# A change to a kernel

A Trainium2 kernel in raw Bass. Each change is traced through the code before it is run; then its result is given, and at the end why.

## The inputs

From the reference program:

~~~python
kernel_name = 'mk_conv_preact_d2_conv_nchw256_r4_df77d2'
~~~

The reference program's inputs, by name, type and shape:

~~~text
x: float32 [8, 64, 16, 16]
L0_conv_in_proj_w: float32 [324, 64]
L0_conv_conv_w: float32 [128, 4]
L0_conv_conv_b: float32 [128]
L0_conv_dt_bias: float32 [4]
L0_conv_A_log: float32 [4]
L0_conv_D: float32 [4]
L0_conv_norm_w: float32 [64]
L0_conv_out_proj_w: float32 [64, 128]
L0_conv_se_w1: float32 [16, 64]
L0_conv_se_b1: float32 [16]
L0_conv_se_w2: float32 [64, 16]
L0_conv_se_b2: float32 [64]
L1_conv_bn1_g: float32 [64]
L1_conv_bn1_b: float32 [64]
L1_conv_bn1_m: float32 [64]
L1_conv_bn1_v: float32 [64]
L1_conv_conv1_w: float32 [64, 64, 3, 3]
L1_conv_bn2_g: float32 [64]
L1_conv_bn2_b: float32 [64]
L1_conv_bn2_m: float32 [64]
L1_conv_bn2_v: float32 [64]
L1_conv_conv2_w: float32 [64, 64, 3, 3]
L1_conv_threshold: float32 [1]
~~~

## The kernel

This version passes the check below. Parts that the changes do not touch are left out, as marked.

~~~python
from contextlib import ExitStack
import numpy as np
import concourse.bass as bass
from concourse import mybir
ALU = mybir.AluOpType
ACT = mybir.ActivationFunctionType
AX = mybir.AxisListType
F32 = mybir.dt.float32
BF16 = mybir.dt.bfloat16
P = 128
BATCH, CH, SIDE = 8, 64, 16
TOK = SIDE * SIDE
HALF_B = BATCH // 2
COLS = HALF_B * TOK
BANK = 512
HEADS, HDIM, NST, TAPS = 4, 16, 32, 4
CHUNK = 64
TILES = BATCH * TOK // P
# ... lines 19 to 25 left out
EPS = 1e-5
MAGIC = 1.5 * 2.0 ** 23
LEVELS = 255.0
# ... lines 29 to 31 left out
V_CBX, V_CBB, V_CBC = 4, 9, 14
V_D, V_NW = 15, 16
V_G1, V_B1, V_M1, V_V1 = 17, 18, 19, 20
V_G2, V_B2, V_M2, V_V2 = 21, 22, 23, 24
V_SB1, V_SB2 = 25, 26
V_TH = 27
V_DTB, V_ALOG = 28, 32
V_PAIR = 36
V_N = 36 + P
K_ID, K_HALF, K_ROW, K_DELTA, K_SEL = 0, 128, 320, 384, 448
K_N = 480
L_1, L_2, L_3, L_N = 0, 64, 96, 128
A_XS, A_B, A_C, A_Z, A_DT = 0, 64, 96, 128, 192
A_TAP = 128
A_N = 208
B_Z0, B_X0, B_O1, B_O2, B_F1, B_F2 = 0, 64, 128, 192, 256, 288
B_N = 416
UP = TAPS - 1 + TOK
def build(nc, x, wa, cw, wb, vec, cst, c1n, c1t, c2t, out):
    with ExitStack() as ctx:
        def sb(name, shape, dt=F32):
            return ctx.enter_context(nc.sbuf_tensor(name, shape, dt))
        def sem(name):
            return ctx.enter_context(nc.semaphore(name))
        x_sb = sb("x_sb", [P, HALF_B, TOK])
        wa_sb = sb("wa_sb", [P, A_N])
        wb_sb = sb("wb_sb", [P, B_N])
        vc = sb("vc", [P, V_N])
        cs = sb("cs", [P, K_N])
        w1n = sb("w1n", [P, W33])
        w1t = sb("w1t", [P, W33])
        w2t = sb("w2t", [P, W33])
        ident = cs[:, K_ID:K_ID + P]
        pair = vc[:, V_PAIR:V_PAIR + P]
        half_ones = cs[:, K_HALF:K_HALF + P]
# ... lines 67 to 70 left out
        st = sb("st", [P, HALF_B, 6])
        mv = sb("mv", [P, HALF_B, 2])
        msq = sb("msq", [P, HALF_B])
# ... lines 74 to 94 left out
        onesq = sb("onesq", [P, P])
        upto = sb("upto", [P, P])
        after = sb("after", [P, P])
# ... lines 98 to 110 left out
        zbf = sb("zbf", [P, BANK], BF16)
        sz = sb("sz", [P, COLS])
        sg0 = sb("sg0", [P, COLS])
        g0 = sb("g0", [P, COLS])
        lxb = sb("lxb", [P, COLS])
        dtw = sb("dtw", [P, IH, HDIM])
        yd = sb("yd", [P, COLS])
        ydx = sb("ydx", [P, COLS])
# ... lines 119 to 134 stand in the diff
        res = sb("res", [P, HALF_B, TOK])
        onep = sb("onep", [P, HALF_B])
        a4 = sb("a4", [P, HALF_B])
        b4 = sb("b4", [P, HALF_B])
        qa = sb("qa", [P, HALF_B, TOK])
        qb = sb("qb", [P, HALF_B, TOK])
        qc = sb("qc", [P, HALF_B, TOK])
        x0_sb = qc[:, :, :].rearrange("p b t -> p (b t)")
        h1 = sb("h1", [P, HALF_B, PSIDE, PSIDE], BF16)
        h2 = sb("h2", [P, HALF_B, PSIDE, PSIDE], BF16)
        o_sb = sb("o_sb", [P, HALF_B, TOK])
        preload = sb("preload", [P, 1])
        wk1 = sb("wk1", [P, 9, CH], BF16)
        wk2 = sb("wk2", [P, 9, CH], BF16)
        wsum = sb("wsum", [P, 4])
        wjunk = sb("wjunk", [P, W33])
        wmv = sb("wmv", [P, 2, 2])
        aw = sb("aw", [P, 2])
        mxs = sb("mxs", [1, CH])
        mxr = sb("mxr", [1, 1])
        sc = sb("sc", [P, 64])
        bnp = sb("bnp", [P, 8])
# ... lines 157 to 163 stand in the diff
            sem(n) for n in ("ld_x0", "ld_x1", "ld_wa", "ld_cw", "ld_vec", "ld_cst", "ld_wb"))
# ... lines 165 to 172 stand in the diff
        ones_ready, cw_ready, tap_ready, zero_u = (sem(n) for n in ("ones_ready", "cw_ready", "tap_ready", "zero_u"))
        xs_proj, b_proj, c_proj, dt_proj, z_proj, z0_proj, x0_proj = (
            sem(n) for n in ("xs_proj", "b_proj", "c_proj", "dt_proj", "z_proj", "z0_proj", "x0_proj"))
        x_silu, b_silu, c_silu = (sem(n) for n in ("x_silu", "b_silu", "c_silu"))
        a_ready, dt_arg, dt_neg, dt_exp, dt_ready, da_ready, parts_ready = (
            sem(n) for n in ("a_ready", "dt_arg", "dt_neg", "dt_exp", "dt_ready", "da_ready", "parts_ready"))
        row_ready, rows_sb, sums_ready, lx_ready, dl_ready = (
            sem(n) for n in ("row_ready", "rows_sb", "sums_ready", "lx_ready", "dl_ready"))
        spread, scanned = sem("spread"), sem("scanned")
        silu_z, z0_silu, gate_sb, gated0 = sem("silu_z"), sem("z0_silu"), sem("gate_sb"), sem("gated0")
        g_half, g_ready, g_sb, m_ready = (sem(n) for n in ("g_half", "g_ready", "g_sb", "m_ready"))
        dt_wide, prefix_sums, lxb_ready, yd_zero, yd_ready, ydx_ready = (
            sem(n) for n in ("dt_wide", "prefix_sums", "lxb_ready", "yd_zero", "yd_ready", "ydx_ready"))
# ... lines 186 to 194 stand in the diff
            sem(n) for n in ("relu1", "h1_ready", "conv1", "relu2", "h2_ready", "conv2", "o_done"))
        a4_ready, aw_ready, mxr_ready, norm_ready, hard_ready, w_mm, w_copy, w_pool, w_act = (sem(n) for n in ("a4_ready", "aw_ready", "mxr_ready", "norm_ready", "hard_ready", "w_mm", "w_copy", "w_pool", "w_act"))
        std_ready, w_norm, w_int, wq_ready, bn_ready, norm_w_ready, abs_sum, act_sum, w_stats, bn1_ready = (
            sem(n) for n in ("std_ready", "w_norm", "w_int", "wq_ready", "bn_ready", "norm_w_ready", "abs_sum", "act_sum", "w_stats", "bn1_ready"))
        block = ctx.enter_context(nc.Block())
        tiles = [(j, b, k) for j in range(2) for b in range(2) for k in range(2)]
        def tile(j, b, k, h=0):
            return 8 * j + 4 * b + 2 * k + h
        def wide(ap, n):
            return ap.unsqueeze(2).broadcast_to([ap.shape[0], ap.shape[1], n])
        @block.sync
        def _(sp):
            sp.dma_start(x_sb[:, 0:2, :], x[:, 0:2, :]).then_inc(ld_x0, 16)
            sp.dma_start(vc[:, :], vec).then_inc(ld_vec, 16)
            sp.dma_start(wa_sb[:, :], wa).then_inc(ld_wa, 16)
            sp.dma_start(w2t[:, :], c2t).then_inc(ld_w2t, 16)
            sp.dma_start(w1t[:, :], c1t).then_inc(ld_w1t, 16)
# ... lines 212 to 218 left out
        def _(pe):
            mul = nc.tensor.matmul
            def pair_stats(bank, col, turn):
                o = ps[:, bank, col:col + 2 * HALF_B].rearrange("p (b e) -> p b e", e=2)
                pe.wait_ge(mv_ready, turn)
                mul(o, pair, mv[:, :, :], start=True, stop=False)
                pe.wait_ge(msq_ready, turn)
                mul(o[:, :, 1], pair, msq[:, :], start=False, stop=True).then_inc(gm_ready, 1)
            def keep_warm(count, bank=WARM):
                for _ in range(count):
                    mul(ps[:, bank, :], zbf[:, 0:P], zbf[:, :], start=True, stop=True)
# ... lines 230 to 238 left out
            for j in range(2):
                for b in range(2):
# ... lines 241 to 244 left out
                    for k in range(2):
                        col = HEADS * tile(j, b, k)
                        at = TAPS - 1 + P * k
# ... lines 248 to 251 left out
            def half(p):
                return slice(CH * p, CH * p + CH)
# ... lines 254 to 311 left out
            def inner_products(p, b):
                s = slice(64 * p + 32 * b, 64 * p + 32 * b + 32)
                for j in range(2):
                    for c in range(4):
                        k, c2 = divmod(c, 2)
                        t = slice(CHUNK * c, CHUNK * c + CHUNK)
                        col = CHUNK * (4 * j + 2 * k + p)
# ... lines 319 to 321 left out
            def x_to_tokens(j):
                pe.wait_ge(x_silu, j + 1)
                for b in range(2):
                    for k in range(2):
                        col = P * (2 * b + k)
                        last = nc.tensor.transpose(ps[:, XTB[j], col:col + P], xc[:, 2 * j + b, P * k:P * k + P], ident)
                last.then_inc(xt_ready, 1)
            def gate(bank, at, done):
                for h, j, p in halves:
                    last = mul(ps[half(p), bank[j], :], at[half(h), :], u[half(h), 2 * j:2 * j + 2, TAPS - 1:UP], start=True, stop=True,
                               tile_position=(CH * h, CH * p))
# ... lines 333 to 363 left out
                inner_products(0, b)
            for b in range(2):
                pe.wait_ge(g_half, b + 1)
                inner_products(1, b)
            pe.wait_ge(w_pool, 1)
            pe.wait_ge(w_stats, 2)
# ... lines 370 to 375 stand in the diff
                for q in range(4):
                    p, b = divmod(q, 2)
                    o = ps[32 * q:32 * q + 32, HB, :].rearrange("p (c j e) -> p c j e", j=2, e=CH)[:, :, j, :]
                    for c in (1, 2):
                        mul(o[:, c], bt[:, 2 * j, q, :], x2b[:, c - 1, 2 * j + b, p, :], start=(j == 0 and c == 1), stop=False)
            for j in range(2):
                for q in range(4):
                    p, b = divmod(q, 2)
                    o = ps[32 * q:32 * q + 32, HB, :].rearrange("p (c j e) -> p c j e", j=2, e=CH)[:, :, j, :]
# ... lines 385 to 389 left out
            def inside(j, b):
                for c2 in range(2):
                    s = half(c2)
                    for k in range(2):
                        for e in range(2):
                            for p in range(2):
                                for pr in range(2):
                                    q0 = 64 * p + 32 * pr
                                    i, head = tile(j, b, k, p), 2 * pr + e
                                    col = CHUNK * (2 * b + k)
                                    last = mul(ps[q0:q0 + 32, YA[j][c2], col:col + CHUNK], xdz[s, i, head, :, :], mm[s, i, head, :],
                                               start=(b, k, e) == (0, 0, 0), stop=(b, k, e) == (1, 1, 1), tile_position=(64 * c2, q0))
                return last
            pe.wait_ge(h_ready, 1)
            pe.wait_ge(scanned, 8)
            for j in range(2):
                for p in range(2):
                    for b in range(2):
                        q = 2 * p + b
                        s = slice(32 * q, 32 * q + 32)
                        for c in range(1, 4):
                            col = CHUNK * (4 * j + c)
# ... lines 412 to 487 stand in the diff
                    for far in range(2):
                        b = turn + 2 * far
                        for row in (0, CH):
                            col = CH - row if far else row
                            last = mul(ps[col:col + CH, CONV[turn] + far, 0:TOK], wk[row:row + CH, tap, :],
                                       src[row:row + CH, b, dy:dy + SIDE, dx:dx + SIDE], start=(tap == 0), stop=(tap == 8),
                                       tile_position=(row, col))
                return last
            pe.wait_ge(wq_ready, 1)
            for turn in range(2):
                pe.wait_ge(h1_ready, turn + 1)
                conv(turn, wk1, h1).then_inc(conv1, 1)
            pe.wait_ge(wq_ready, 2)
            for turn in range(2):
                pe.wait_ge(h2_ready, turn + 1)
                conv(turn, wk2, h2).then_inc(conv2, 1)
        @block.scalar
        def _(act):
            go = nc.scalar.activation
# ... lines 507 to 521 left out
            def spread_of(c, w):
# ... lines 523 to 526 left out
                go(wjunk[:, :], w[:, :], ACT.Square, scale=1.0 / W33 ** 0.5, bias=wsum[:, 2 + c:3 + c],
                   accum_out=wmv[:, c, 1:2]).then_inc(w_stats, 1)
# ... lines 529 to 553 left out
            for j in range(2):
                go(xc[:, 2 * j:2 * j + 2, :], ps[:, XS[j], :].rearrange("p (b t) -> p b t", b=2), ACT.Silu,
                   bias=vc[:, V_CBX:V_CBX + 1]).then_inc(x_silu, 1)
# ... lines 557 to 559 left out
            for j in range(2):
                go(sg0[:, BANK * j:BANK * j + BANK], ps[:, ZB[j], :], ACT.Silu).then_inc(z0_silu, 1)
            act.wait_ge(bt_ready, 1)
            go(bt[:, :, :, :].rearrange("p c q n -> p (c q n)"), ps[:, BTB, :], ACT.Copy).then_inc(bt_sb, 1)
            act.wait_ge(x0_proj, 1)
            for j in range(2):
                go(x0_sb[:, BANK * j:BANK * j + BANK], ps[:, ZB[j], :], ACT.Copy).then_inc(gate_sb, 1)
            g_by_b = gsb[:, :, :].rearrange("p (j b i) t -> p b j (i t)", j=2, b=2)
            for b in range(2):
                act.wait_ge(g_ready, b + 1)
                go(g_by_b[:, b], ps[:, GB[b], :].rearrange("p (j c) -> p j c", j=2), ACT.Copy).then_inc(g_sb, 1)
            act.wait_ge(w_mm, 3)
            go(sc[:, 12:15], ps[:, STAT, 96:99], ACT.Copy).then_inc(w_copy, 1)
            act.wait_ge(z_proj, 1)
            for j in range(2):
# ... lines 575 to 607 stand in the diff
                go(qc[:, bs, :], ps[:, CONV[turn]:CONV[turn] + 2, 0:TOK], ACT.Relu,
                   scale=bnp[:, 2:3], bias=bnp[:, 3:4]).then_inc(relu2, 1)
        @block.vector
        def _(dve):
            n = [0]
            def seal(ins):
                n[0] += 1
                ins.then_inc(dve_step, 1)
                dve.wait_ge(dve_step, n[0])
            vec_ = nc.vector
            ts, tt, stt = vec_.tensor_scalar, vec_.tensor_tensor, vec_.scalar_tensor_tensor
            def channel_stats(turn):
                for b in range(HALF_B):
                    last = vec_.bn_aggr(mv[:, b, :], st[:, b, :])
                last.then_inc(mv_ready, 1)
                dve.wait_ge(mv_ready, turn)
                tt(msq[:, :], mv[:, :, 0], mv[:, :, 0], ALU.mult).then_inc(msq_ready, 1)
            def group_stats(bank, col, turn):
                g = ps[:, bank, col:col + 2 * HALF_B].rearrange("p (b e) -> p b e", e=2)
                dve.wait_ge(gm_ready, turn)
                seal(vec_.tensor_copy(gmean[:, :], g[:, :, 0]))
                seal(stt(gvar[:, :], gmean[:, :], -1.0, gmean[:, :], ALU.mult, ALU.mult))
                stt(gvar[:, :], g[:, :, 1], EPS, gvar[:, :], ALU.add, ALU.add).then_inc(var_ready, 1)
# ... lines 631 to 637 stand in the diff
                dve.wait_ge(ld, 16)
                for b in (2 * m, 2 * m + 1):
                    last = vec_.bn_stats(st[:, b, :], x_sb[:, b, :])
            seal(last)
            channel_stats(1)
            group_stats(STAT, 0, 1)
# ... lines 644 to 646 left out
            for b in (0, 2):
                ts(u[:, b, TAPS - 1:UP], x_sb[:, b, :], rstd[:, b:b + 1], nbias[:, b:b + 1], ALU.mult, ALU.add).then_inc(u_dve, 1)
            dve.wait_ge(ld_wa, 16)
            dve.wait_ge(cw_ready, 1)
            tt(wtap[:, :, :], ps[:, CWB, :].rearrange("p (k c) -> p k c", k=TAPS),
               wa_sb[:, 0:A_TAP].unsqueeze(1).broadcast_to([P, TAPS, A_TAP]), ALU.mult).then_inc(tap_ready, 1)
# ... lines 653 to 676 left out
            def parts(step):
                for c2 in range(2):
# ... lines 679 to 681 left out
                    if step == 0:
                        ins = vec_.tensor_copy(damp[s, :, c2, 0, :], d)
                    elif step == 1:
                        ins = tt(r3, d, damp[s, :, c2, 0, :], ALU.subtract)
                    elif step == 2:
                        ins = vec_.tensor_copy(damp[s, :, c2, 1, :], r3)
                    else:
                        ins = tt(damp[s, :, c2, 2, :], r3, damp[s, :, c2, 1, :], ALU.subtract).then_inc(parts_ready, 1)
# ... lines 690 to 735 left out
            def blocks(j, b):
                i4 = slice(8 * j + 4 * b, 8 * j + 4 * b + 4)
                g = gsb[:, i4, :].unsqueeze(2).broadcast_to([P, 4, HEADS, CHUNK])
                tt(mm[:, i4, :, :], ell[:, j, :, b, :, :], g, ALU.mult).then_inc(m_ready, 1)
            def decayed(j):
                at = slice(BANK * j, BANK * j + BANK)
                later = lambda ap: ap.rearrange("p (b t) -> p b t", b=2)[:, :, CHUNK:TOK]
                dve.wait_ge(yi_ready, 2)
                tt(later(yd[:, at]), ps[:, YI[0]:YI[0] + 2, TOK * j + CHUNK:TOK * j + TOK], later(lxb[:, at]), ALU.mult).then_inc(yd_ready, 1)
                dve.wait_ge(yd_ready, j + 1)
                stt(ydx[:, at], xc[:, 2 * j:2 * j + 2, :].rearrange("p b t -> p (b t)"), vc[:, V_D:V_D + 1], yd[:, at],
                    ALU.mult, ALU.add).then_inc(ydx_ready, 1)
            def gated_y(j):
                at = slice(BANK * j, BANK * j + BANK)
                dve.wait_ge(ya_ready, j + 1)
                dve.wait_ge(ydx_ready, j + 1)
                by_chunk = "p (m c t) -> p m c t"
                a0 = YA[j][0]
                seal(tt(y1[:, at].rearrange(by_chunk, c=2, t=CHUNK),
# ... lines 755 to 787 stand in the diff
            decayed(0)
            dve.wait_ge(silu_z, 2)
# ... lines 790 to 823 stand in the diff
            dve.wait_ge(nbias_ready, 2)
# ... lines 825 to 830 stand in the diff
                return ts(qb[:, bs, :], qa[:, bs, :], 0.0, LEVELS, ALU.max, ALU.min)
# ... lines 832 to 843 stand in the diff
            seal(last)
            for turn, bs in enumerate(ROUNDS):
                dve.wait_ge(relu2, turn + 1)
                seal(ts(qb[:, bs, :], qc[:, bs, :], LEVELS, MAGIC, ALU.min, ALU.add))
# ... lines 848 to 858 stand in the diff
            n = [0]
            def seal(ins):
                n[0] += 1
                ins.then_inc(pool_step, 1)
                pool.wait_ge(pool_step, n[0])
            gp = nc.gpsimd
            gp.memset(onesq[:, :], 1.0).then_inc(ones_ready, 1)
            pool.wait_ge(ones_ready, 1)
            seal(gp.memset(mhalf[:, :], -0.5))
            seal(gp.memset(dam[:, :], 0.0))
            gp.memset(damp[:, :, :, :, :], 0.0).then_inc(zero_dam, 1)
            pool.wait_ge(zero_dam, 1)
            gp.memset(xdz[:, :, :, :, :], 0.0).then_inc(zero_xdz, 1)
# ... lines 872 to 878 stand in the diff
            pool.wait_ge(var_ready, 1)
            gp.tensor_tensor(rstd[:, :], gvar[:, :], mhalf[:, :], ALU.pow).then_inc(rstd_ready, 1)
            pool.wait_ge(rstd_ready, 1)
            pool.wait_ge(ld_cst, 16)
            gp.affine_select(upto[:, :], half_ones, [[1, P]], ALU.is_ge, 0.0, base=0, channel_multiplier=-1)
            gp.affine_select(after[:, :], half_ones, [[-1, P]], ALU.is_gt, 0.0, base=0, channel_multiplier=1)
            gp.affine_select(after2[:, :], onesq[:, :], [[-1, P]], ALU.is_gt, 0.0, base=0, channel_multiplier=1).then_inc(masks_ready, 1)
            pool.wait_ge(masks_ready, 1)
            gp.tensor_scalar(rsel[:, :], cs[:, K_ROW:K_ROW + CHUNK], 1.0, 0.0, ALU.mult, ALU.add).then_inc(sel_ready, 1)
            pool.wait_ge(sel_ready, 1)
            gp.tensor_scalar(sel[:, :, :].rearrange("p e (c s) -> p (e c) s", c=2), wide(cs[0:SELK, K_SEL:K_SEL + 2 * GRP], CHUNK),
                             1.0, 0.0, ALU.mult, ALU.add).then_inc(sel_ready, 1)
            pool.wait_ge(sel_ready, 2)
            gp.tensor_scalar(delta[:, :].rearrange("p (e t) -> p e t", t=CHUNK),
                             cs[:, K_DELTA:K_DELTA + CHUNK].unsqueeze(1).broadcast_to([P, 8, CHUNK]),
                             1.0, 0.0, ALU.mult, ALU.add).then_inc(delta_ready, 1)
            pool.wait_ge(delta_ready, 1)
            pool.wait_ge(dt_ready, 1)
            gp.tensor_scalar(dtw[:, :, :], wide(dtp[:, :], HDIM), 1.0, 0.0, ALU.mult, ALU.add).then_inc(dt_wide, 1)
# ... lines 898 to 908 stand in the diff
            pool.wait_ge(w_copy, 2)
            pool.wait_ge(w_stats, 2)
            seal(gp.tensor_tensor(sc[:, 1:2], sc[:, 1:2], sc[:, 34:35], ALU.pow))
            seal(gp.tensor_tensor(sc[:, 2:3], sc[:, 0:1], sc[:, 1:2], ALU.mult))
            gp.tensor_tensor(sc[:, 24:25], vc[:, V_TH:V_TH + 1], sc[:, 2:3], ALU.subtract).then_inc(norm_ready, 1)
            pool.wait_ge(hard_ready, 1)
            gp.tensor_scalar(sc[:, 9:11], wmv[:, :, 0], sc[:, 8:9], None, ALU.mult).then_inc(w_pool, 1)
            pool.wait_ge(w_pool, 1)
            seal(gp.tensor_scalar(bnp[:, 4:5], vc[:, V_V1:V_V1 + 1], EPS, None, ALU.add))
# ... lines 918 to 935 left out
            gp.tensor_scalar(sc[:, 16:18], sc[:, 6:8], sc[:, 8:9], None, ALU.mult).then_inc(w_pool, 1)
            pool.wait_ge(w_pool, 2)
            pool.wait_ge(gate_sb, 2)
            for m in range(2):
                at = slice(BANK * m, BANK * m + BANK)
                gp.tensor_tensor(g0[:, at], sg0[:, at], x0_sb[:, at], ALU.mult).then_inc(gated0, 1)
                pool.wait_ge(gated0, m + 1)
            pool.wait_ge(w_copy, 4)
            seal(gp.tensor_scalar(sc[:, 36:37], sc[:, 12:13], float(W33), -1.0, ALU.mult, ALU.add))
            seal(gp.tensor_tensor(sc[:, 36:37], sc[:, 36:37], sc[:, 34:35], ALU.pow))
            seal(gp.tensor_scalar(sc[:, 38:40], sc[:, 18:20], sc[:, 36:37], None, ALU.mult))
            seal(gp.tensor_tensor(sc[:, 38:40], sc[:, 38:40], sc[:, 32:34], ALU.pow))
# ... lines 948 to 960 stand in the diff
            pool.wait_ge(var_ready, 2)
            gp.tensor_tensor(rstd[:, :], gvar[:, :], mhalf[:, :], ALU.pow).then_inc(rstd_ready, 1)
def constants():
    c = np.zeros((P, K_N), np.float32)
    r = np.arange(P)
    c[:, K_ID:K_ID + P] = np.eye(P)
    c[:, K_HALF:K_HALF + P] = r[:, None] // 64 == r[None] // 64
    c[:, K_HALF + P:K_HALF + P + CH] = r[:, None] < 64
# ... lines 969 to 980 left out
def kernel(x, L0_conv_in_proj_w, L0_conv_conv_w, L0_conv_conv_b, L0_conv_dt_bias, L0_conv_A_log, L0_conv_D, L0_conv_norm_w,
# ... lines 982 to 991 left out
    for h in range(2):
# ... lines 993 to 997 left out
        for j in range(2):
            at = A_DT + 8 * j + 4 * (h ^ j)
# ... lines 1000 to 1008 left out
    for col, s, rep in ((V_CBX, slice(0, 64), 2), (V_CBB, slice(64, 96), 4), (V_CBC, slice(96, 128), 4)):
        vec[:, col] = np.tile(cb[s], rep)
    vec[:, V_D] = np.tile(np.repeat(np.asarray(L0_conv_D), HDIM), 2)
    for col, a in ((V_NW, L0_conv_norm_w), (V_G1, L1_conv_bn1_g), (V_B1, L1_conv_bn1_b), (V_M1, L1_conv_bn1_m),
                   (V_V1, L1_conv_bn1_v), (V_G2, L1_conv_bn2_g), (V_B2, L1_conv_bn2_b), (V_M2, L1_conv_bn2_m),
                   (V_V2, L1_conv_bn2_v), (V_SB2, L0_conv_se_b2)):
        vec[:, col] = np.tile(np.asarray(a), 2)
    vec[0:32, V_SB1] = np.tile(np.asarray(L0_conv_se_b1), 2)
# ... lines 1017 to 1036 left out
~~~

## The check

Each version is built for the chip and then run in the instruction-level simulator with its race detector on. The run must end, and the outputs must be finite and agree with the reference within bounds. A version can fail by a data race, a semaphore race, a deadlock, NaN or inf, wrong values, a read of memory that it has not written, or a refusal by the build. The simulator fills memory that was never written with NaN and refuses most reads of bytes that still belong to an earlier tile.

## Change 1, to the kernel above

~~~diff
--- before.py
+++ after.py
@@ -119,16 +119,21 @@
         y1 = sb("y1", [P, COLS])
         yg = sb("yg", [P, COLS])
         ysq = sb("ysq", [P, COLS])
-        ms = sb("ms", [P, TILES])
-        sd = sb("sd", [P, TILES])
         r0 = sb("r0", [P, TILES])
         rt = sb("rt", [P, TILES])
         rr = sb("rr", [P, TILES])
-        on = sb("on", [P, TILES, CH])
-        wo2 = sb("wo2", [P, 2, P])
+        yn = sb("yn", [P, COLS])
+        wo2 = sb("wo2", [P, CH])
+        epsc = sb("epsc", [1, 8])
+        ysum = sb("ysum", [P, HALF_B])
+        osq = sb("osq", [P, HALF_B])
+        oxs = sb("oxs", [P, HALF_B])
+        mom = sb("mom", [P, HALF_B, 2])
+        mt = sb("mt", [P, HALF_B])
+        junk_a = sb("junk_a", [P, TOK])
+        junk_v = sb("junk_v", [P, TOK])
         g0s = sb("g0s", [P, HALF_B])
         s4 = sb("s4", [P, HALF_B])
-        ones = sb("ones", [P, 1])
         f1 = sb("f1", [32, HALF_B])
         sg = sb("sg", [P, HALF_B])
         x1 = sb("x1", [P, HALF_B, TOK])
@@ -157,7 +162,7 @@
         ps = ctx.enter_context(nc.psum_tensor("ps", [P, 8, BANK], F32))
         XS, BC, DTB, STAT, WARM, CWB = (0, 1), (2, 3), 4, 7, 6, 0
         LXB, SPREAD, GB, ZB, XTB, BTB = (5, 6), (5, 6), (2, 3), (2, 3), (0, 1), 4
-        HB, YI, YA, OUT_T, SSQ, PO = 4, (5, 6), ((0, 1), (2, 3)), (5, 6), (0, 2), (4, 7)
+        HB, YI, YA, SSQ, RB, PO = 4, (5, 6), ((0, 1), (2, 3)), (0, 2), (5, 6), (4, 7)
         SE, CONV = (0, 1), (2, 5)
         ROUNDS = (slice(0, 4, 2), slice(1, 4, 2))
         ld_x0, ld_x1, ld_wa, ld_cw, ld_vec, ld_cst, ld_wb = (
@@ -165,8 +170,8 @@
         ld_w1n, ld_w1t, ld_w2t = (sem(n) for n in ("ld_w1n", "ld_w1t", "ld_w2t"))
         st_out = sem("st_out")
         dve_step, pool_step = sem("dve_step"), sem("pool_step")
-        zero_bf, zero_dam, zero_xdz, zero_conv, masks_ready = (
-            sem(n) for n in ("zero_bf", "zero_dam", "zero_xdz", "zero_conv", "masks_ready"))
+        zero_bf, zero_dam, zero_xdz, zero_conv, zero_eps, masks_ready = (
+            sem(n) for n in ("zero_bf", "zero_dam", "zero_xdz", "zero_conv", "zero_eps", "masks_ready"))
         sel_ready, delta_ready = sem("sel_ready"), sem("delta_ready")
         mv_ready, msq_ready, gm_ready, var_ready, rstd_ready, nbias_ready, u_dve, u_act = (
             sem(n) for n in ("mv_ready", "msq_ready", "gm_ready", "var_ready", "rstd_ready", "nbias_ready", "u_dve", "u_act"))
@@ -186,9 +191,10 @@
         xt_ready, bt_ready, bt_sb, xd_ready, x2_ready = (
             sem(n) for n in ("xt_ready", "bt_ready", "bt_sb", "xd_ready", "x2_ready"))
         s_ready, h_ready, yi_ready, ya_ready = (sem(n) for n in ("s_ready", "h_ready", "yi_ready", "ya_ready"))
-        yg_ready, ysq_ready, out_t, ssq_ready, ms_ready, sd_ready, on_ready, o_ready = (
-            sem(n) for n in ("yg_ready", "ysq_ready", "out_t", "ssq_ready", "ms_ready", "sd_ready", "on_ready", "o_ready"))
-        rr_ready, g0_sum, osum_ready = sem("rr_ready"), sem("g0_sum"), sem("osum_ready")
+        yg_ready, ysq_ready, ssq_ready, r0_ready, rr_ready, rr_wide, yn_ready, o_ready = (
+            sem(n) for n in ("yg_ready", "ysq_ready", "ssq_ready", "r0_ready", "rr_ready", "rr_wide", "yn_ready", "o_ready"))
+        g0_sum, osum_ready, osq_ready, oxs_ready, mom_ready = (
+            sem(n) for n in ("g0_sum", "osum_ready", "osq_ready", "oxs_ready", "mom_ready"))
         s4_ready, f1_ready, f1_sb, f2_ready, sg_ready, x1_ready = (
             sem(n) for n in ("s4_ready", "f1_ready", "f1_sb", "f2_ready", "sg_ready", "x1_ready"))
         relu1, h1_ready, conv1, relu2, h2_ready, conv2, o_done = (
@@ -370,6 +376,8 @@
             mul(ps[:, STAT, 96:99], half_ones, sc[:, 8:11], start=True, stop=True).then_inc(w_mm, 1)
             pe.wait_ge(g_sb, 2)
             gate(ZB, wa_sb[:, A_Z:A_Z + CH], z_proj)
+            pe.wait_ge(scanned, 8)
+            keep_warm(6, SPREAD[1])
             pe.wait_ge(bt_sb, 1)
             pe.wait_ge(x2_ready, 6)
             for j in range(2):
@@ -412,76 +420,87 @@
                             last = mul(ps[half(p), YI[b], col:col + CHUNK], hc[s, c - 1, j, :],
                                        csilu[s, j, CHUNK * c:CHUNK * c + CHUNK], start=True, stop=True, tile_position=(32 * q, 64 * p))
                 last.then_inc(yi_ready, 1)
-            pe.wait_ge(xd_ready, 4)
-            pe.wait_ge(m_ready, 1)
-            inside(0, 0)
-            pe.wait_ge(m_ready, 2)
-            inside(0, 1).then_inc(ya_ready, 1)
-            pe.wait_ge(w_pool, 2)
-            mul(ps[:, STAT, 112:114], half_ones, sc[:, 16:18], start=True, stop=True).then_inc(w_mm, 1)
-            pe.wait_ge(silu_z, 2)
-            pe.wait_ge(m_ready, 3)
-            inside(1, 0)
             def gated_share(j):
                 for p in range(2):
                     h = p ^ j
                     mul(ps[half(h), PO[j], :], wb_sb[half(p), B_O1:B_O1 + CH], g0[half(p), BANK * j:BANK * j + BANK],
                         start=True, stop=False, tile_position=(CH * p, CH * h))
             def squares(j):
+                pe.wait_ge(yg_ready, j + 1)
+                mul(ps[:, SSQ[j], 0:8], onesq[0:1, :], epsc[:, :], start=True, stop=False)
                 pe.wait_ge(ysq_ready, j + 1)
                 for t in range(4):
                     at = slice(BANK * j + P * t, BANK * j + P * t + P)
-                    last = mul(ps[:, SSQ[j], 2 * t:2 * t + 2], ysq[:, at], cs[:, K_HALF + CH * j:K_HALF + CH * j + P:CH], start=True, stop=True)
+                    last = mul(ps[:, SSQ[j], 2 * t:2 * t + 2], ysq[:, at], cs[:, K_HALF + CH * j:K_HALF + CH * j + P:CH], start=False, stop=(t == 3))
                 last.then_inc(ssq_ready, 1)
-            def project(j):
-                for t in range(4):
-                    at = slice(BANK * j + P * t, BANK * j + P * t + P)
-                    last = mul(ps[:, OUT_T[j], P * t:P * t + P], yg[:, at], wo2[:, j, :], start=True, stop=True)
-                last.then_inc(out_t, 1)
-            squares(0)
+            def widen(j, b):
+                for k in range(2):
+                    for p in range(2):
+                        i = tile(j, b, k, p ^ j)
+                        col = P * (2 * b + k)
+                        last = mul(ps[half(p), RB[j], col:col + P], rr[:, i:i + 1].broadcast_to([P, CH]), ident, start=True, stop=True)
+                last.then_inc(rr_wide, 1)
+            def project(j, b):
+                pe.wait_ge(yn_ready, 2 * j + b + 1)
+                for p in range(2):
+                    h = p ^ j
+                    at = BANK * j + TOK * b
+                    last = mul(ps[half(h), PO[j], TOK * b:TOK * b + TOK], wo2[half(p), :], yn[half(p), at:at + TOK],
+                               start=False, stop=(b == 1), tile_position=(CH * p, CH * h))
+                last.then_inc(o_ready, 1)
+            def out_sums(j):
+                for p in range(2):
+                    h = p ^ j
+                    mul(ps[half(h), SE[0], 16 + 2 * j:18 + 2 * j], wb_sb[half(p), B_O1:B_O1 + CH], g0s[half(p), 2 * j:2 * j + 2],
+                        start=True, stop=False, tile_position=(CH * p, CH * h))
+                    last = mul(ps[half(h), SE[0], 16 + 2 * j:18 + 2 * j], wo2[half(p), :], ysum[half(p), 2 * j:2 * j + 2],
+                               start=False, stop=True, tile_position=(CH * p, CH * h))
+                last.then_inc(osum_ready, 1)
+            pe.wait_ge(xd_ready, 4)
+            pe.wait_ge(m_ready, 1)
+            inside(0, 0)
+            pe.wait_ge(m_ready, 2)
+            inside(0, 1).then_inc(ya_ready, 1)
+            pe.wait_ge(gated0, 2)
+            gated_share(0)
+            pe.wait_ge(m_ready, 3)
+            inside(1, 0)
+            pe.wait_ge(w_pool, 2)
+            mul(ps[:, STAT, 112:114], half_ones, sc[:, 16:18], start=True, stop=True).then_inc(w_mm, 1)
             pe.wait_ge(m_ready, 4)
             inside(1, 1).then_inc(ya_ready, 1)
-            pe.wait_ge(norm_w_ready, 1)
-            pe.wait_ge(yd_ready, 2)
-            project(0)
-            pe.wait_ge(gated0, 2)
-            gated_share(0)
-            squares(1)
-            project(1)
+            pe.wait_ge(zero_eps, 1)
+            squares(0)
             pe.wait_ge(w_copy, 4)
             gated_share(1)
-            def out_sums(j):
-                pe.wait_ge(on_ready, j + 1)
-                for p in range(2):
-                    h = p ^ j
-                    mul(ps[half(h), SE[j], 16:18], wb_sb[half(p), B_O1:B_O1 + CH], g0s[half(p), 2 * j:2 * j + 2], start=True, stop=False,
-                        tile_position=(CH * p, CH * h))
-                for b in range(2):
-                    for k in range(2):
-                        i = tile(j, b, k)
-                        last = mul(ps[:, SE[j], 16 + b:17 + b], on[:, i:i + 2, :].rearrange("p h e -> p (h e)"), ones[:, :],
-                                   start=False, stop=(b, k) == (1, 1))
-                last.then_inc(osum_ready, 1)
-            def back(j, *ts):
-                for t in ts:
-                    i = 8 * j + 2 * t
-                    last = mul(ps[:, PO[j], P * t:P * t + P], on[:, i:i + 2, :].rearrange("p h e -> p (h e)"), ident,
-                               start=False, stop=(t == 3))
-                return last
-            pe.wait_ge(yg_ready, 2)
+            keep_warm(2, YA[0][1])
+            squares(1)
+            pe.wait_ge(rr_ready, 1)
+            widen(0, 0)
+            widen(0, 1)
+            pe.wait_ge(norm_w_ready, 1)
+            project(0, 0)
+            pe.wait_ge(rr_ready, 2)
+            widen(1, 0)
+            widen(1, 1)
+            project(0, 1)
+            project(1, 0)
             pe.wait_ge(g0_sum, 2)
+            pe.wait_ge(yn_ready, 4)
             out_sums(0)
             out_sums(1)
-            back(0, 0, 1)
+            project(1, 1)
             pe.wait_ge(s4_ready, 1)
-            mul(ps[0:32, SE[0], 0:4], wb_sb[:, B_F1:B_F1 + 32], s4[:, :], start=True, stop=True).then_inc(f1_ready, 1)
-            back(0, 2, 3).then_inc(o_ready, 1)
+            mul(ps[0:32, SE[1], 0:4], wb_sb[:, B_F1:B_F1 + 32], s4[:, :], start=True, stop=True).then_inc(f1_ready, 1)
+            sums2 = ps[:, SE[0], 24:24 + 2 * HALF_B].rearrange("p (b e) -> p b e", e=2)
+            mul(sums2, pair, mv[:, :, :], start=True, stop=False)
+            mul(sums2[:, :, 1], pair, msq[:, :], start=False, stop=False)
             pe.wait_ge(f1_sb, 1)
-            mul(ps[:, SE[1], 0:4], wb_sb[0:32, B_F2:B_F2 + P], f1[:, :], start=True, stop=True).then_inc(f2_ready, 1)
-            back(1, 0, 1, 2, 3).then_inc(o_ready, 1)
-            keep_warm(11)
-            pair_stats(SE[0], 8, 2)
-            keep_warm(15)
+            mul(ps[:, SE[1], 4:8], wb_sb[0:32, B_F2:B_F2 + P], f1[:, :], start=True, stop=True).then_inc(f2_ready, 1)
+            keep_warm(4, CONV[0])
+            pe.wait_ge(mom_ready, 4)
+            mul(sums2, pair, mom[:, :, :], start=False, stop=True).then_inc(gm_ready, 1)
+            keep_warm(16, CONV[0])
             def conv(turn, wk, src):
                 for tap in range(9):
                     dy, dx = divmod(tap, 3)
@@ -575,33 +594,42 @@
                 go(sz[:, BANK * j:BANK * j + BANK], ps[:, ZB[j], :], ACT.Silu).then_inc(silu_z, 1)
             act.wait_ge(s_ready, 1)
             go(hc[:, :, :, :].rearrange("p c j e -> p (c j e)"), ps[:, HB, 0:6 * CH], ACT.Copy).then_inc(h_ready, 1)
+            go(preload[:, :], vc[:, V_V1:V_V1 + 1], ACT.Abs_reciprocal_sqrt)
             act.wait_ge(w_mm, 4)
             go(sc[:, 18:20], ps[:, STAT, 112:114], ACT.Copy).then_inc(w_copy, 1)
-            go(preload[:, :], vc[:, V_V1:V_V1 + 1], ACT.Sqrt)
-            def signed_weights(c, w, wk):
-                act.wait_ge(w_int, c + 1)
-                go(wk[:, :, :].rearrange("p a c -> p (a c)"), w[:, :], ACT.Copy, scale=2.0, bias=-LEVELS).then_inc(wq_ready, 1)
-            for j in range(2):
+            def squared(j):
                 act.wait_ge(yg_ready, j + 1)
                 go(ysq[:, BANK * j:BANK * j + BANK], yg[:, BANK * j:BANK * j + BANK], ACT.Square).then_inc(ysq_ready, 1)
-                act.wait_ge(ms_ready, j + 1)
-                go(sd[:, 8 * j:8 * j + 8], ms[:, 8 * j:8 * j + 8], ACT.Sqrt).then_inc(sd_ready, 1)
+            def first_root(j):
+                act.wait_ge(ssq_ready, j + 1)
+                go(r0[:, 8 * j:8 * j + 8], ps[:, SSQ[j], 0:8], ACT.Abs_reciprocal_sqrt, scale=1.0 / CH).then_inc(r0_ready, 1)
+            def out_square(b):
+                act.wait_ge(o_ready, b + 1)
+                go(junk_a[:, :], ps[:, PO[b // 2], TOK * (b % 2):TOK * (b % 2) + TOK], ACT.Square,
+                   accum_out=osq[:, b:b + 1]).then_inc(osq_ready, 1)
+                act.wait_ge(osq_ready, b + 1)
+            squared(0)
+            first_root(0)
+            squared(1)
+            first_root(1)
             go(preload[:, :], vc[:, V_V1:V_V1 + 1], ACT.Sigmoid)
             act.wait_ge(w_pool, 1)
             go(sc[:, 26:27], sc[:, 24:25], ACT.Sigmoid, scale=-1.0).then_inc(w_act, 1)
+            out_square(0)
+            out_square(1)
+            out_square(2)
+            act.wait_ge(f1_ready, 1)
+            go(f1[:, :], ps[0:32, SE[1], 0:4], ACT.Relu, scale=1.0 / TOK, bias=vc[0:32, V_SB1:V_SB1 + 1]).then_inc(f1_sb, 1)
+            out_square(3)
+            act.wait_ge(f2_ready, 1)
+            go(sg[:, :], ps[:, SE[1], 4:8], ACT.Sigmoid, bias=vc[:, V_SB2:V_SB2 + 1]).then_inc(sg_ready, 1)
             act.wait_ge(std_ready, 1)
             for c, (w, ld) in enumerate(((w1t, ld_w1t), (w2t, ld_w2t))):
                 act.wait_ge(ld, 16)
-                go(w[:, :], w[:, :], ACT.Identity, scale=sc[:, 40 + c:41 + c], bias=sc[:, 44 + c:45 + c]).then_inc(w_norm, 1)
-            act.wait_ge(f1_ready, 1)
-            go(f1[:, :], ps[0:32, SE[0], 0:4], ACT.Relu, scale=1.0 / TOK, bias=vc[0:32, V_SB1:V_SB1 + 1]).then_inc(f1_sb, 1)
-            act.wait_ge(f2_ready, 1)
-            go(sg[:, :], ps[:, SE[1], 0:4], ACT.Sigmoid, bias=vc[:, V_SB2:V_SB2 + 1]).then_inc(sg_ready, 1)
-            signed_weights(0, w1t, wk1)
+                go(w[:, :], w[:, :], ACT.Relu, scale=sc[:, 40 + c:41 + c], bias=sc[:, 44 + c:45 + c]).then_inc(w_norm, 1)
             act.wait_ge(a4_ready, 2)
             for b in (2, 3):
                 go(qa[:, b, :], x1[:, b, :], ACT.Relu, scale=a4[:, b:b + 1], bias=b4[:, b:b + 1]).then_inc(relu1, 1)
-            signed_weights(1, w2t, wk2)
             act.wait_ge(bn_ready, 1)
             for turn, bs in enumerate(ROUNDS):
                 act.wait_ge(conv1, turn + 1)
@@ -631,7 +659,6 @@
             def negative_bias(turn):
                 dve.wait_ge(rstd_ready, turn)
                 stt(nbias[:, :], gmean[:, :], -1.0, rstd[:, :], ALU.mult, ALU.mult).then_inc(nbias_ready, 1)
-            vec_.memset(ones[:, :], 1.0)
             vec_.memset(u[:, :, 0:TAPS - 1], 0.0).then_inc(zero_u, 1)
             vec_.memset(zbf[:, :], 0.0).then_inc(zero_bf, 1)
             for m, ld in enumerate((ld_x0, ld_x1)):
@@ -755,33 +782,36 @@
                         ps[:, a0:a0 + 2, 0:4 * CHUNK].rearrange("p c (m t) -> p m c t", t=CHUNK),
                         ydx[:, at].rearrange(by_chunk, c=2, t=CHUNK), ALU.add))
                 tt(yg[:, at], y1[:, at], sz[:, at], ALU.mult).then_inc(yg_ready, 1)
-            def integer_weights(c, w):
+            def integer_weights(c, w, wk):
                 dve.wait_ge(w_norm, c + 1)
-                seal(ts(w[:, :], w[:, :], 1.0, -1.0, ALU.min, ALU.max))
-                seal(ts(w[:, :], w[:, :], 1.0, LEVELS / 2, ALU.add, ALU.mult))
-                ts(w[:, :], w[:, :], MAGIC, MAGIC, ALU.add, ALU.subtract).then_inc(w_int, 1)
+                seal(ts(w[:, :], w[:, :], LEVELS, MAGIC, ALU.min, ALU.add))
+                ts(wk[:, :, :].rearrange("p a c -> p (a c)"), w[:, :], MAGIC, LEVELS / 2, ALU.subtract, ALU.subtract).then_inc(wq_ready, 1)
             def gate_sums(j):
                 dve.wait_ge(gated0, j + 1)
                 vec_.tensor_reduce(g0s[:, 2 * j:2 * j + 2], g0[:, BANK * j:BANK * j + BANK].rearrange("p (b t) -> p b t", b=2),
                                    AX.X, ALU.add).then_inc(g0_sum, 1)
-            def mean_square(j):
-                dve.wait_ge(ssq_ready, j + 1)
-                ts(ms[:, 8 * j:8 * j + 8], ps[:, SSQ[j], 0:8], 1.0 / CH, EPS, ALU.mult, ALU.add).then_inc(ms_ready, 1)
-            def normalize(j):
+            def root(j):
                 at = slice(8 * j, 8 * j + 8)
-                dve.wait_ge(sd_ready, j + 1)
-                seal(vec_.reciprocal(r0[:, at], sd[:, at]))
-                seal(tt(rt[:, at], ms[:, at], r0[:, at], ALU.mult))
+                dve.wait_ge(r0_ready, j + 1)
+                seal(stt(rt[:, at], ps[:, SSQ[j], 0:8], -0.5 / CH, r0[:, at], ALU.mult, ALU.mult))
                 seal(tt(rt[:, at], rt[:, at], r0[:, at], ALU.mult))
-                seal(ts(rt[:, at], rt[:, at], -0.5, 1.5, ALU.mult, ALU.add))
-                tt(rr[:, at], rt[:, at], r0[:, at], ALU.mult).then_inc(rr_ready, 1)
-                dve.wait_ge(rr_ready, j + 1)
-                dve.wait_ge(out_t, j + 1)
-                tt(on[:, at, :], ps[:, OUT_T[j], :].rearrange("p (i e) -> p i e", e=CH), wide(rr[:, at], CH), ALU.mult).then_inc(on_ready, 1)
+                stt(rr[:, at], rt[:, at], 1.5, r0[:, at], ALU.add, ALU.mult).then_inc(rr_ready, 1)
+            def normalize(j, b):
+                at = slice(BANK * j + TOK * b, BANK * j + TOK * b + TOK)
+                dve.wait_ge(rr_wide, 2 * j + b + 1)
+                stt(yn[:, at], ps[:, RB[j], TOK * b:TOK * b + TOK], 1.0, yg[:, at], ALU.mult, ALU.mult,
+                    accum_out=ysum[:, 2 * j + b:2 * j + b + 1]).then_inc(yn_ready, 1)
+            def out_times_x(b):
+                dve.wait_ge(o_ready, b + 1)
+                stt(junk_v[:, :], ps[:, PO[b // 2], TOK * (b % 2):TOK * (b % 2) + TOK], 1.0, x_sb[:, b, :], ALU.mult, ALU.mult,
+                    accum_out=oxs[:, b:b + 1]).then_inc(oxs_ready, 1)
+                dve.wait_ge(oxs_ready, b + 1)
             dve.wait_ge(g_sb, 2)
             blocks(0, 0)
             blocks(0, 1)
             blocks(1, 0)
+            gate_sums(0)
+            gate_sums(1)
             dve.wait_ge(yd_zero, 1)
             dve.wait_ge(lxb_ready, 2)
             dve.wait_ge(scanned, 8)
@@ -790,34 +820,34 @@
             gated_y(0)
             blocks(1, 1)
             decayed(1)
-            mean_square(0)
             gated_y(1)
-            normalize(0)
-            gate_sums(0)
-            gate_sums(1)
-            mean_square(1)
-            normalize(1)
+            root(0)
+            root(1)
+            normalize(0, 0)
+            normalize(0, 1)
+            normalize(1, 0)
+            normalize(1, 1)
+            out_times_x(0)
             dve.wait_ge(osum_ready, 2)
-            for j in range(2):
-                last = vec_.tensor_copy(s4[:, 2 * j:2 * j + 2], ps[:, SE[j], 16:18])
-            last.then_inc(s4_ready, 1)
-            integer_weights(0, w1t)
-            dve.wait_ge(sg_ready, 1)
+            vec_.tensor_copy(s4[:, :], ps[:, SE[0], 16:20]).then_inc(s4_ready, 1)
+            for b in range(1, HALF_B):
+                out_times_x(b)
             def residual(b):
-                if b % 2 == 0:
-                    dve.wait_ge(o_ready, b // 2 + 1)
                 stt(x1[:, b, :], ps[:, PO[b // 2], TOK * (b % 2):TOK * (b % 2) + TOK], sg[:, b:b + 1], x_sb[:, b, :],
                     ALU.mult, ALU.add).then_inc(x1_ready, 1)
+            dve.wait_ge(s4_ready, 1)
+            dve.wait_ge(sg_ready, 1)
+            stt(mom[:, :, 0], s4[:, :], 1.0 / TOK, sg[:, :], ALU.mult, ALU.mult).then_inc(mom_ready, 1)
+            dve.wait_ge(osq_ready, 4)
+            stt(mt[:, :], osq[:, :], 0.5, sg[:, :], ALU.mult, ALU.mult).then_inc(mom_ready, 1)
+            dve.wait_ge(mom_ready, 2)
+            tt(mt[:, :], mt[:, :], oxs[:, :], ALU.add).then_inc(mom_ready, 1)
+            dve.wait_ge(mom_ready, 3)
+            stt(mom[:, :, 1], mt[:, :], 2.0 / TOK, sg[:, :], ALU.mult, ALU.mult).then_inc(mom_ready, 1)
             residual(0)
-            for b in range(HALF_B):
-                if b < HALF_B - 1:
-                    residual(b + 1)
-                dve.wait_ge(x1_ready, b + 1)
-                last = vec_.bn_stats(st[:, b, :], x1[:, b, :])
-            seal(last)
-            channel_stats(2)
-            group_stats(SE[0], 8, 2)
-            integer_weights(1, w2t)
+            group_stats(SE[0], 24, 2)
+            for b in (2, 1, 3):
+                residual(b)
             negative_bias(2)
             dve.wait_ge(bn1_ready, 1)
             ts(a4[:, :], rstd[:, :], bnp[:, 0:1], None, ALU.mult).then_inc(a4_ready, 1)
@@ -825,6 +855,7 @@
             ts(b4[:, :], nbias[:, :], bnp[:, 0:1], bnp[:, 1:2], ALU.mult, ALU.add).then_inc(a4_ready, 1)
             dve.wait_ge(a4_ready, 2)
             dve.wait_ge(zero_conv, 1)
+            dve.wait_ge(x1_ready, 4)
             def bn_affine(b):
                 return ts(qa[:, b, :], x1[:, b, :], a4[:, b:b + 1], b4[:, b:b + 1], ALU.mult, ALU.add)
             def clip(bs):
@@ -832,12 +863,14 @@
             def round_off(bs):
                 ts(h1[:, bs, 1:1 + SIDE, 1:1 + SIDE], qb[:, bs, :].rearrange("p b (y x) -> p b y x", x=SIDE), MAGIC, MAGIC,
                    ALU.add, ALU.subtract).then_inc(h1_ready, 1)
+            integer_weights(0, w1t, wk1)
             bn_affine(0)
             seal(bn_affine(1))
             for turn, bs in enumerate(ROUNDS):
                 dve.wait_ge(relu1, turn + 1)
                 seal(clip(bs))
                 round_off(bs)
+            integer_weights(1, w2t, wk2)
             seal(ts(onep[:, :], rstd[:, :], 1.0, None, ALU.add))
             for b in range(HALF_B):
                 last = ts(res[:, b, :], x1[:, b, :], onep[:, b:b + 1], nbias[:, b:b + 1], ALU.mult, ALU.add)
@@ -848,11 +881,11 @@
                 ts(h2[:, bs, 1:1 + SIDE, 1:1 + SIDE], qb[:, bs, :].rearrange("p b (y x) -> p b y x", x=SIDE), MAGIC, None,
                    ALU.subtract).then_inc(h2_ready, 1)
             dve.wait_ge(conv2, 1)
-            stt(o_sb[:, ROUNDS[0], :], ps[:, CONV[0]:CONV[0] + 2, 0:TOK], 1.0 / (LEVELS * LEVELS), res[:, ROUNDS[0], :],
+            stt(o_sb[:, ROUNDS[0], :], ps[:, CONV[0]:CONV[0] + 2, 0:TOK], 2.0 / (LEVELS * LEVELS), res[:, ROUNDS[0], :],
                 ALU.mult, ALU.add).then_inc(o_done, 1)
             dve.wait_ge(conv2, 2)
             for far in range(2):
-                stt(o_sb[:, 1 + 2 * far, :], ps[:, CONV[1] + far, 0:TOK], 1.0 / (LEVELS * LEVELS), res[:, 1 + 2 * far, :],
+                stt(o_sb[:, 1 + 2 * far, :], ps[:, CONV[1] + far, 0:TOK], 2.0 / (LEVELS * LEVELS), res[:, 1 + 2 * far, :],
                     ALU.mult, ALU.add).then_inc(o_done, 1)
         @block.gpsimd
         def _(pool):
@@ -872,7 +905,8 @@
             pool.wait_ge(zero_xdz, 1)
             gp.memset(yd[:, :].rearrange("p (b t) -> p b t", t=TOK)[:, :, 0:CHUNK], 0.0).then_inc(yd_zero, 1)
             pool.wait_ge(yd_zero, 1)
-            seal(gp.memset(wo2[:, :, :], 0.0))
+            gp.memset(epsc[:, :], CH * EPS).then_inc(zero_eps, 1)
+            pool.wait_ge(zero_eps, 1)
             gp.memset(h1[:, :, :, :], 0.0)
             gp.memset(h2[:, :, :, :], 0.0).then_inc(zero_conv, 1)
             pool.wait_ge(zero_conv, 1)
@@ -898,11 +932,7 @@
             pool.wait_ge(dt_wide, 1)
             pool.wait_ge(ld_vec, 16)
             pool.wait_ge(ld_wb, 16)
-            for j in range(2):
-                for p in range(2):
-                    s, h = slice(CH * p, CH * p + CH), p ^ j
-                    ins = gp.tensor_scalar(wo2[s, j, CH * h:CH * h + CH], wb_sb[s, B_O2:B_O2 + CH], vc[s, V_NW:V_NW + 1], None, ALU.mult)
-            ins.then_inc(norm_w_ready, 1)
+            gp.tensor_scalar(wo2[:, :], wb_sb[:, B_O2:B_O2 + CH], vc[:, V_NW:V_NW + 1], None, ALU.mult).then_inc(norm_w_ready, 1)
             pool.wait_ge(norm_w_ready, 1)
             seal(gp.memset(sc[:, 32:34], 0.5))
             seal(gp.memset(sc[:, 34:36], -1.0))
@@ -948,13 +978,15 @@
             seal(gp.tensor_scalar(sc[:, 38:40], sc[:, 38:40], 1e-6, None, ALU.add))
             seal(gp.tensor_tensor(sc[:, 40:42], sc[:, 38:40], sc[:, 34:36], ALU.pow))
             seal(gp.tensor_tensor(sc[:, 42:44], sc[:, 4:6], sc[:, 34:36], ALU.mult))
-            gp.tensor_tensor(sc[:, 44:46], sc[:, 42:44], sc[:, 40:42], ALU.mult).then_inc(std_ready, 1)
+            seal(gp.tensor_tensor(sc[:, 44:46], sc[:, 42:44], sc[:, 40:42], ALU.mult))
+            seal(gp.tensor_scalar(sc[:, 40:42], sc[:, 40:42], LEVELS / 2, None, ALU.mult))
+            gp.tensor_scalar(sc[:, 44:46], sc[:, 44:46], 1.0, LEVELS / 2, ALU.add, ALU.mult).then_inc(std_ready, 1)
             pool.wait_ge(std_ready, 1)
             pool.wait_ge(w_act, 1)
             seal(gp.tensor_tensor(sc[:, 27:28], sc[:, 8:9], sc[:, 26:27], ALU.subtract))
             seal(gp.tensor_tensor(sc[:, 27:28], sc[:, 27:28], sc[:, 26:27], ALU.add))
             seal(gp.tensor_tensor(bnp[:, 2:3], bnp[:, 5:6], sc[:, 27:28], ALU.mult))
-            seal(gp.tensor_scalar(bnp[:, 2:3], bnp[:, 2:3], 1.0 / LEVELS, None, ALU.mult))
+            seal(gp.tensor_scalar(bnp[:, 2:3], bnp[:, 2:3], 2.0 / LEVELS, None, ALU.mult))
             seal(gp.tensor_tensor(bnp[:, 3:4], bnp[:, 7:8], sc[:, 27:28], ALU.mult))
             gp.tensor_scalar(bnp[:, 3:4], bnp[:, 3:4], LEVELS, None, ALU.mult).then_inc(bn_ready, 1)
             pool.wait_ge(bn_ready, 1)
~~~

### Trace

1. The hunks in order.
 - Buffers: `ms`, `sd`, `on` and `ones` go. `yn`, `epsc`, `ysum`, `osq`, `oxs`, `mom`, `mt` and `junk_*` come, and `wo2` becomes [P, CH].
 - Banks: `OUT_T` goes, `RB` = (5, 6) comes, and `SE` = (0, 1) stays.
 - Semaphores: `zero_eps`, `r0_ready`, `rr_wide`, `yn_ready`, `osq_ready`, `oxs_ready` and `mom_ready` are added.
 - PE: `keep_warm(6, SPREAD[1])`, new `squares`, `widen`, `project`, `out_sums`, `sums2`, and warm-ups on banks 1 and 2. The `silu_z` wait goes.
 - ACT: reciprocal roots, `out_square`, and weights through Relu.
 - DVE: `root`, `normalize(j, b)`, `out_times_x`, moments, and integer weights straight into `wk`.
 - Pool: `epsc`, smaller `wo2`, `sc` scaling, and the 2.0/LEVELS factor.

2. Is the removed `pe.wait_ge(silu_z, 2)` still needed? `inside(1, 0)` writes `YA[1]` = banks 2, 3, which ACT reads as `ZB` in the two `silu_z` activations. PE waits `h_ready` 1 before `inside`. That increment sits on the `hc` copy, issued by ACT after both Silus, and the Trainium skill (PSUM page) gives ScalarE a strict FIFO queue. Covered by `h_ready`.

3. Norm arithmetic. `epsc` = 64·EPS in [1, 8]; the K=1 product with `onesq[0:1, :]` puts 64·EPS in columns 0..7. For t = 0, 1, 3 the squares add at columns 0:2, 2:4, 6:8 with `start=False`. ACT scales by 1/64, giving 1/sqrt(mean + EPS). DVE computes (−0.5·v·r0² + 1.5)·r0, a Newton step. `epsc` is covered by `zero_eps` 1, and bank 0 or 2 by `yg_ready` j+1.

4. `widen` indices. out[m, n] = Σ rr[k, i]·ident[k, n] = rr[n, i]. j=0, p=1 uses h=1, the column summing partitions 64..127. j=1, p=1 uses h=0; the slice starting at K_HALF+64 picks partitions ≥ 64 first, so this matches. Last: j=1, b=1, k=1, p=0 gives i = 15, columns 384:512. Values are right.

5. Does `widen` overlap earlier readers of banks 5, 6? `decayed(1)` reads YI before `ydx_ready` 2 and `gated_y(1)`, and `rr_ready` 1 comes later on DVE. That is ordered.

6. Does `widen` overlap its own reader? `widen(0, 0)` writes bank 5 columns 0:256 and raises `rr_wide` to 1. DVE `normalize(0, 0)` waits only `rr_wide` 1 and reads bank 5 on all 128 partitions. PE goes straight on to `widen(0, 1)`, writing bank 5 columns 256:512. No wait stands between them. Bytes are disjoint, yet bank and quadrants are the same. The PSUM page of the Trainium skill says a TensorE write with a VectorE read on one bank × quadrant collides even at disjoint columns. Nothing orders this pair. The same shape recurs for j=1 on bank 6.

7. `project` and its readers. `project(0, 0)` raises `o_ready` to 1, then ACT `out_square(0)` and DVE `out_times_x(0)` both read bank 4 columns 0:256, with no order between the two. PE issues `project(0, 1)` into bank 4 columns 256:512 after `rr_ready` 2 and `yn_ready` 2, neither of which waits for those readers. So a PE write can meet two readers in bank 4. The same happens in bank 7 with `project(1, 0)` and `project(1, 1)`.

8. `out_sums` on one bank. Old code used `SE[j]`; now both j use bank 0.
 - j=0: (row, column) tiles (0, 0), then (64, 64).
 - j=1: (0, 64), then (64, 0).
 The pair (64, 64), (0, 64) writes bank 0 partitions 64..127 from different row tiles back to back. The passing code separates such pairs: `YA[j][c2]` gives each row tile a bank, and `inner_products(1, b)` follows a `g_half` wait. Here no semaphore intervenes. The tensor page keeps matmuls in program order, but the PSUM page reports errors or wrong sums for different row tiles of one tiling mode in one bank × quadrant.

9. Start flags in bank 0. The j=1 start clears bits after the j=0 groups have ended, so the data stay. `sums2` starts after `s4_ready` 1, so the copy of columns 16:20 is done. `f1` and `f2` use bank 1, with `f1_sb` between them. `sums2` opens once and accumulates `msq` and `mom` without another start in bank 0.

10. Moments. `mv` and `msq` still hold the statistics of x, since no second `channel_stats` runs. x1 = sg·o + x: the mean gains sg·s4/256. The second moment gains (2/256)·sg·(0.5·osq·sg + oxs), which equals sg²E[o²] + 2·sg·E[o·x]. `mom_ready` runs 1, 2, 3, 4, and PE waits 4. `gm_ready` reaches 2. Correct.

11. Warm-ups. Bank 6 after `scanned` 8 has the guard that YI uses. Bank 1 comes after `yg_ready` 1, past the read in `gated_y(0)`. Bank 2 comes after `yn_ready` 4, past `root(1)`. These close.

12. Weights. Relu of 127.5·(w+1), min 255, rounding, then −127.5 gives k−127.5, half the old 2k−255. Half-integers up to 127.5 fit bf16's eight significant bits. The factors 2.0/LEVELS and 2.0/(LEVELS²) restore the scale. `sc[:, 44:46]` takes the unscaled `sc[:, 40:42]` under `seal`. `wq_ready` reaches 1 and 2 on DVE.

13. Deadlock. ACT's order `out_square(2)`, `f1`, `out_square(3)`, `f2` needs `o_ready` 3, `s4_ready`, then `o_ready` 4. PE issues `project(1, 1)` before waiting `s4_ready`. DVE's copy needs only `osum_ready` 2, which PE raises before. The early `gate_sums` needs `gated0` 2; the printed Pool path reaches it through `w_copy` and `gate_sb`, which ACT issues without the later DVE work. Some Pool lines are left out; no cycle shows.

14. Weighing. Arithmetic, counts and byte-level ordering hold. What stays open is bank sharing: bank 5 between `widen(0, 1)` and `normalize(0, 0)`, met first and unordered on every schedule. Bank 4 follows with PE, ACT and DVE together, then bank 0 between row tiles. A detector working at bank level would stop at bank 5; one working by bytes alone would not. The forecast is a PSUM bank conflict, with real doubt about the detector's granularity.

Verdict before the run: it fails with a data race (chance of passing: 42 in 100).

### Result

The version failed with a data race.

~~~text
PsumBankConflict: PSUM bank conflict (core 0): DVE READ(ps) and the earlier PE WRITE(ps) both use PSUM bank 5, partitions 0-31, and nothing orders them: the earlier instruction is PE instruction #433 and engine DVE is only synchronized with PE instructions through #430.
Prior Instruction I-563 :  PE Matmult out=[dt.float32@ps_set+2944:[[4096, 64], [1, 128]]] in=[dt.float32@cs_set:[[480, 128], [1, 128]], dt.float32@rr_set+6:[[16, 128], [0, 64]]] start_tensor_calc=True stop_tensor_calc=True tile_size=(128, 64) tile_position=(0, 0) 
Current Instruction I-1054 : DVE TensorScalarPtr wait:S[rr_wide]>=1 out=[dt.float32@yn_set:[[1024, 128], [1, 256]], dt.float32@ysum_set:[[4, 128], [1, 1]]] in=[dt.float32@ps_set+2560:[[4096, 128], [1, 256]], 1, dt.float32@yg_set:[[1024, 128], [1, 256]]] op0=AluOpType.mult reverse0=False op1=AluOpType.mult reverse1=False apply_transpose=False is_tensor_scalar_addr=False is_scalar_tensor_tensor=True is_tensor_tensor_scan=False negate_second_output=False  update:S[yn_ready]++1
~~~

## Trying a fix

Step 6 found it: PE #433 is a `widen(0, 1)` matmul, past the #430 that `rr_wide` 1 covers; DVE I-1054 is `normalize(0, 0)`. Each bank 5 or 6 reader needs both widenings. Steps 7 and 8 name the same slip; those sites are mended too.

~~~diff
--- before.py
+++ after.py
@@ -452,7 +452,7 @@
                 for p in range(2):
                     h = p ^ j
-                    mul(ps[half(h), SE[0], 16 + 2 * j:18 + 2 * j], wb_sb[half(p), B_O1:B_O1 + CH], g0s[half(p), 2 * j:2 * j + 2],
+                    mul(ps[half(h), SE[j], 16:18], wb_sb[half(p), B_O1:B_O1 + CH], g0s[half(p), 2 * j:2 * j + 2],
                         start=True, stop=False, tile_position=(CH * p, CH * h))
-                    last = mul(ps[half(h), SE[0], 16 + 2 * j:18 + 2 * j], wo2[half(p), :], ysum[half(p), 2 * j:2 * j + 2],
+                    last = mul(ps[half(h), SE[j], 16:18], wo2[half(p), :], ysum[half(p), 2 * j:2 * j + 2],
                                start=False, stop=True, tile_position=(CH * p, CH * h))
                 last.then_inc(osum_ready, 1)
@@ -605,5 +605,5 @@
                 go(r0[:, 8 * j:8 * j + 8], ps[:, SSQ[j], 0:8], ACT.Abs_reciprocal_sqrt, scale=1.0 / CH).then_inc(r0_ready, 1)
             def out_square(b):
-                act.wait_ge(o_ready, b + 1)
+                act.wait_ge(o_ready, 2 * (b // 2) + 2)
                 go(junk_a[:, :], ps[:, PO[b // 2], TOK * (b % 2):TOK * (b % 2) + TOK], ACT.Square,
                    accum_out=osq[:, b:b + 1]).then_inc(osq_ready, 1)
@@ -799,9 +799,9 @@
             def normalize(j, b):
                 at = slice(BANK * j + TOK * b, BANK * j + TOK * b + TOK)
-                dve.wait_ge(rr_wide, 2 * j + b + 1)
+                dve.wait_ge(rr_wide, 2 * j + 2)
                 stt(yn[:, at], ps[:, RB[j], TOK * b:TOK * b + TOK], 1.0, yg[:, at], ALU.mult, ALU.mult,
                     accum_out=ysum[:, 2 * j + b:2 * j + b + 1]).then_inc(yn_ready, 1)
             def out_times_x(b):
-                dve.wait_ge(o_ready, b + 1)
+                dve.wait_ge(osq_ready, 2 * (b // 2) + 2)
                 stt(junk_v[:, :], ps[:, PO[b // 2], TOK * (b % 2):TOK * (b % 2) + TOK], 1.0, x_sb[:, b, :], ALU.mult, ALU.mult,
                     accum_out=oxs[:, b:b + 1]).then_inc(oxs_ready, 1)
@@ -830,5 +830,5 @@
             out_times_x(0)
             dve.wait_ge(osum_ready, 2)
-            vec_.tensor_copy(s4[:, :], ps[:, SE[0], 16:20]).then_inc(s4_ready, 1)
+            vec_.tensor_copy(s4[:, :].rearrange("p (j b) -> p j b", j=2), ps[:, SE[0]:SE[0] + 2, 16:18]).then_inc(s4_ready, 1)
             for b in range(1, HALF_B):
                 out_times_x(b)
~~~

Counts 2 and 4 of `rr_wide` and `o_ready` end PE's writes before any read of banks 5, 6, 4 or 7. Counts 2 and 4 of `osq_ready` put ACT's reads of a `PO` bank before DVE's. `out_sums` gets one row tile per half and bank. No cycle appears: `project(1, 1)` precedes the `s4_ready` wait, and `s4` needs only `osq_ready` 2. The main risk is a hidden fault in the later moments or weights. Chance of passing: 82 in 100.

The patched version passed the check.

The patched version was not run on a chip. It cures the fault by giving up the overlap of `normalize` and the `PO` readers with the next matmuls into the same bank, and the overlap of ACT's and DVE's reads of one `PO` bank. Corrections: step 8 is another hazard, two PE row tiles; "Each bank 5 or 6 reader" and "any read" leave out `decayed`'s earlier reads; "`s4` needs only `osq_ready` 2" leaves out `osum_ready` 2. No run tested the `PO` or `SE[j]` hunks alone.

## Why change 1 failed

The Trainium skill's PSUM page gives the rule: two engines on one bank and quadrant must be ordered, whatever the columns. Before the change, `out_t` rose only after the last matmul into its bank, and `on` was computed after that.

On a chip the results could be wrong if the two accesses meet in time: that page measures a TensorE write against a VectorE read at one bank and quadrant as `PSUM_COLLISION`, with colliding reads mostly returning wrong data.

The trace in hindsight. Step 6 decided it. Step 4 has a harmless slip: "Last: j=1, b=1, k=1, p=0 gives i = 15"; the last trip has p=1 and i = `tile(1, 1, 1, 0)` = 14.

The result settles step 14's doubt: the detector reports a conflict by bank and partition group even where the bytes are disjoint. The run stopped before it could report on step 7's conflicts, and it said nothing of step 8's row tiles. The patched version has neither: the counts of `o_ready` and `osq_ready` order the users of each `PO` bank, and `SE[j]` separates the sums. Step 13's Pool path rested partly on left-out lines.

To carry over. When a change raises one semaphore per part of a PSUM bank so that a reader can start early, check that waits order that reader, before or after, against every other engine's access to the same bank and quadrant, reads included, even at other columns.
